# A change to a kernel

A Trainium2 kernel in raw Bass. Each change is traced through the code before it is run; then its result is given, and at the end why.

## The inputs

The reference program's inputs, by name, type and shape:

~~~text
L0_attn_x: float32 [1, 2048, 128]
L0_attn_Wq: float32 [128, 128]
L0_attn_Wk: float32 [128, 128]
L0_attn_Wv: float32 [128, 128]
L0_attn_Wo: float32 [128, 128]
L0_ffn_router_w: float32 [8, 128]
L0_ffn_gate_w: float32 [8, 352, 128]
L0_ffn_up_w: float32 [8, 352, 128]
L0_ffn_down_w: float32 [8, 128, 352]
L1_attn_w_qkv: float32 [128, 3072]
L1_attn_w_conv: float32 [16, 1, 13, 1]
L1_attn_w_fc: float32 [1024, 128]
L1_attn_b_fc: float32 [128]
L1_ffn_gate_w: float32 [8, 128]
L1_ffn_wg: float32 [8, 64, 128]
L1_ffn_wu: float32 [8, 64, 128]
L1_ffn_wd: float32 [8, 128, 64]
L1_ffn_sg: float32 [64, 128]
L1_ffn_su: float32 [64, 128]
L1_ffn_sd: float32 [128, 64]
~~~

## The kernel

This version passes the check below. Parts that the changes do not touch are left out, as marked.

~~~python
from contextlib import ExitStack
import concourse.bass as bass
from concourse import mybir
ALU = mybir.AluOpType
ACT = mybir.ActivationFunctionType
AX = mybir.AxisListType.X
F32 = mybir.dt.float32
BF16 = mybir.dt.bfloat16
I32 = mybir.dt.int32
NT = 16
NS = 32
NTS = 23
NSTRIP = 64
# ... lines 14 to 24 left out
    def wait_ge(self, name, value):
        if value > self.passed.get(name, 0):
            self.engine.wait_ge(self.sems[name], value)
            self.passed[name] = value
def e3(v):
    return v.rearrange("p (c e) -> p c e", e=8)
# ... lines 31 to 34 left out
def over(v, n):
    return v.unsqueeze(2).to_broadcast([v.shape[0], v.shape[1], n])
class Memory:
    def __init__(self, nc, ctx):
        def sb(name, words, parts=128, dt=F32):
            return ctx.enter_context(nc.sbuf_tensor(name, [parts, words], dt))
        self.xs = nc.dram_tensor("xs", (NTS * 128, 129), F32, kind="Internal").ap()
        self.ys = nc.dram_tensor("ys", (2048 + NTS * 128, 128), F32, kind="Internal").ap()
        self.xs_v = self.xs.rearrange("(t p) d -> p t d", p=128)
# ... lines 44 to 50 stand in the diff
        RB = self.RB = sb("RB", 8192)
        RC = self.RC = sb("RC", NS * 8 * 18 + 16)
        RD = self.RD = sb("RD", 4096)
        RE = self.RE = sb("RE", 4096)
        RP = self.RP = sb("RP", 6144)
        con = sb("con", 308)
        self.ident, self.sel, self.hmask = con[:, 0:128], con[:, 128:144], con[:, 144:148]
        self.ones4, self.centre = con[:, 148:180], con[:, 180:308]
        self.con = con
        self.wqk = sb("wqk", 256)
        self.wv = sb("wv", 128)
        self.wo = sb("wo", 136)
        self.won = sb("won", 128)
        self.st = sb("st", 16 * 6)
        self.mv = sb("mv", 32)
        self.sd = sb("sd", 16)
# ... lines 67 to 73 stand in the diff
        self.cst = sb("cst", 360)
        self.tri = sb("tri", 256, dt=BF16)
# ... lines 76 to 82 stand in the diff
        self.KB = RA[:, 0:8192].rearrange("p (s h k) -> p s h k", h=4, k=32)
        self.VB = RA[:, 8192:16384].rearrange("p (s g f) -> p s g f", g=4, f=32)
# ... lines 85 to 91 stand in the diff
        self.RNX = RC[:, 3392:4416]
        self.EV = [RE[:, 2064 + 512 * k:2576 + 512 * k] for k in range(2)]
        self.OTN = [RE[:, 3088 + 256 * k:3344 + 256 * k] for k in range(2)]
# ... lines 95 to 101 stand in the diff
        self.DW = RB[:, 0:3072].rearrange("p (e k n) -> p e k n", e=8, k=3)
        self.WV = RB[:, 7168:8192]
        self.MM = [RA[:, 11264 + 2048 * k:13312 + 2048 * k].rearrange("p (j c d) -> p j c d", j=4, c=4)
                   for k in range(2)]
        self.WqT = RB[0:64, 3072:5120].rearrange("p (h d) -> p h d", h=16)
        self.WkT = RB[0:64, 5120:7168].rearrange("p (h d) -> p h d", h=16)
        self.TZ = RC[:, 0:2240].rearrange("p (h n) -> p h n", h=16)
        self.WF = RC[0:64, 2240:4288].rearrange("p (h d) -> p h d", h=16)
        self.W3 = RD[:, 0:1160]
        self.D3 = RD[:, 1160:1800].rearrange("p (k n) -> p k n", k=5)
        F = RP
# ... lines 113 to 125 left out
        self.XB = RP[:, 4096 + 1536:4096 + 1568]
# ... lines 127 to 129 left out
        self.E3 = [RP[:, 2048 * k:2048 * k + 2048] for k in range(2)]
# ... lines 131 to 133 left out
        F = RP[:, 4096:6144]
# ... lines 135 to 142 left out
        self.G = RP[:, 0:512]
        self.ones_row = self.cst[0:1, 32:160]
        self.eye = self.cst[:, 160:192].unsqueeze(1).to_broadcast([128, 4, 32])
        self.sums3, self.rec3, self.nm3 = self.sc2[:, 27:31], sm[:, 1024:1028], sm[:, 1028:1032]
        self.M1 = [sm[:, 1040 + 16 * k:1056 + 16 * k] for k in range(4)]
        self.R1_ = [sm[:, 1104 + 16 * k:1120 + 16 * k] for k in range(4)]
        F = RP
        self.SG2 = [F[:, 512 + 576 * k:1088 + 576 * k] for k in range(2)]
        self.H2 = [F[:, 1664 + 576 * k:2240 + 576 * k] for k in range(2)]
# ... lines 152 to 157 stand in the diff
def strips_of(b):
    return range(3 * b, min(3 * b + 3, NSTRIP))
def cells_of(u):
# ... lines 161 to 174 stand in the diff
    return 3 * (TURNS.index((kind, k)) % 2)
def wait_turn(w, kind, k):
    n = TURNS.index((kind, k)) - 2
    if n >= 0:
        kind, k = TURNS[n]
        if kind == "set":
# ... lines 181 to 188 stand in the diff
def keys_made(w, b):
    if b == 0:
# ... lines 191 to 196 stand in the diff
    PS, ident, XNTv = m.PS, m.ident, m.XNTv
    def turn0(b):
        w.wait_ge("xn0", 4 * b + 4)
        w.wait_ge("ldc", 16)
        if b >= 2:
            w.wait_ge("ev0", b - 1)
            w.wait_ge("lx", b - 1)
        for k in range(4):
            t = e.transpose(PS[b % 2][:, 128 * k:128 * k + 128], m.XNv[:, 4 * b + k, :], ident)
        t.then_inc(S["tp0"], 1)
# ... lines 207 to 222 left out
    def values(b):
        bank = finish_banks(m, b)[2]
        w.wait_ge("ev0", b + 1)
        w.wait_ge("ldw2", 64)
        for t_ in range(16):
            for h in range(4):
                t = e.matmul(bank[32 * h:32 * h + 32, 32 * t_:32 * t_ + 32],
                             m.XNT[:, 512 * b + 32 * t_:512 * b + 32 * t_ + 32], m.wv[:, 32 * h:32 * h + 32],
                             start=True, stop=True)
        t.then_inc(S["mv"], 1)
    def expand(b):
        for z in range(2):
            bank = finish_banks(m, b)[z]
            w.wait_ge("rnw", 2 * b + z + 1)
            for k in range(4):
                t = e.matmul(bank[:, 128 * k:128 * k + 128], m.RNX[:, 512 * z + 128 * k:512 * z + 128 * k + 128], ident,
                             start=True, stop=True)
            t.then_inc(S["rnx"], 1)
    def serve(b):
        wait_turn(w, "serve", b)
        expand(b)
        values(b)
# ... lines 245 to 264 left out
    values(0)
# ... lines 266 to 275 left out
    def scores(u):
        wait_turn(w, "set", u)
        if u < 2:
            w.wait_ge("qkc", 16)
            w.wait_ge("nrm", 4)
            w.wait_ge("lx", 4)
        for i in range(3):
            for x in cells_of(u):
                g, b = x % 4, x // 4
                if i < len(strips_of(b)):
                    s, r = strips_of(b)[i], slice(32 * g, 32 * g + 32)
                    w.wait_ge("qn", 2 * (s // 16) + 2)
                    keys_made(w, s // 16)
                    w.wait_ge("qpad", 1)
# ... lines 290 to 317 stand in the diff
        w.wait_ge("evo", min(8, k + 2))
        w.wait_ge("wre", 2)
        for z in range(2):
# ... lines 321 to 337 stand in the diff
    X, PS = m.Xv, m.PS
    def norm0(b):
        f = slice(4 * b, 4 * b + 4)
        w.wait_ge(f"ldx{b}", 16)
        for c in range(4 * b, 4 * b + 4):
            e.bn_stats(m.st[:, 6 * c:6 * c + 6], X[:, c, :]).then_inc(S["bn0"], 1)
        for c in range(4 * b, 4 * b + 4):
            w.wait_ge("bn0", 4 * b + c + 1)
            e.bn_aggr(m.mv[:, 2 * c:2 * c + 2], m.st[:, 6 * c:6 * c + 6]).then_inc(S["bn0"], 1)
        w.wait_ge("bn0", 8 * b + 8)
        e.tensor_scalar(m.sd0[:, f], m.var[:, f, 1], 1e-5, None, ALU.add).then_inc(S["va"], 1)
        w.wait_ge("sq", b + 1)
        e.reciprocal(m.rs[:, f], m.sd0[:, f]).then_inc(S["rs"], 1)
        w.wait_ge("rs", b + 1)
        for c in range(4 * b, 4 * b + 4):
            e.tensor_scalar(m.XNv[:, c, :], X[:, c, :], m.mv[:, 2 * c:2 * c + 1], m.rs[:, c:c + 1],
                            ALU.subtract, ALU.mult).then_inc(S["xn0"], 1)
    def roots(b):
        f = slice(128 * b, 128 * b + 128)
# ... lines 357 to 359 left out
        e.reciprocal(m.RN[:, f], m.RN[:, f]).then_inc(S["rn"], 1)
    def normal(b):
        q = slice(128 + 512 * b, 640 + 512 * b)
        bank = finish_banks(m, b)
        w.wait_ge("qkc", 4 * b + 4)
        w.wait_ge("rnx", 2 * b + 1)
        e.tensor_tensor(m.QT[:, q], bank[0], m.QK[b][:, 0:512], ALU.mult).then_inc(S["qn"], 1)
        w.wait_ge("rnx", 2 * b + 2)
# ... lines 368 to 387 stand in the diff
    norm0(0)
    norm0(1)
    norm0(2)
    logits_in(0)
    norm0(3)
    roots(0)
    logits_in(1)
    roots(1)
    normal(0)
    w.wait_ge("qn", 2)
# ... lines 398 to 404 stand in the diff
    roots(3)
    w.wait_ge("ldr", 16)
    e.tensor_copy(m.XE[:, :, 128], m.cst[:, 320:336]).then_inc(S["xeid"], 1)
    w.wait_ge("ldt0", 16)
    e.tensor_copy(m.tri[:, :], m.trif).then_inc(S["cps"], 1)
    def biased(u):
        x = 3 * u
# ... lines 412 to 422 stand in the diff
    def normed(k):
        ev = m.EV[k % 2]
        w.wait_ge("evo", k + 1)
        e.transpose(m.TS, ev[:, 256:512]).then_inc(S["dn"], 1)
        w.wait_ge("dn", 3 * k + 1)
# ... lines 428 to 448 stand in the diff
            w.wait_ge("bn1", 2 * k + c + 1)
            e.bn_aggr(m.mv[:, 2 * c:2 * c + 2], m.st[:, 6 * c:6 * c + 6]).then_inc(S["bn1"], 1)
    for u in range(NSET):
# ... lines 452 to 470 stand in the diff
        w.wait_ge(after, value)
        e.tensor_scalar(x, m.var[:, a:b, 1], 1e-5, None, ALU.add).then_inc(S[name], 1)
        return
    w.wait_ge(name, base + k)
    if k == 1:
        e.tensor_scalar(y.bitcast(I32), x.bitcast(I32), -0.5, float(0x5f3759df), ALU.mult, ALU.add).then_inc(S[name], 1)
    elif k % 3 == 2:
        e.scalar_tensor_tensor(u, y, -0.5, x, ALU.mult, ALU.mult).then_inc(S[name], 1)
    elif k % 3 == 0:
        e.tensor_tensor(u, u, y, ALU.mult).then_inc(S[name], 1)
    else:
        e.scalar_tensor_tensor(y, u, 1.5, y, ALU.add, ALU.mult).then_inc(S[name], 1)
def attention0_scalar(e, w, S, m):
    PS = m.PS
    def root(b):
        f = slice(4 * b, 4 * b + 4)
        w.wait_ge("va", b + 1)
        e.activation(m.sd0[:, f], m.sd0[:, f], ACT.Sqrt).then_inc(S["sq"], 1)
    def turned0(b):
        w.wait_ge("tp0", b + 1)
        e.activation(m.XNT[:, 512 * b:512 * b + 512], PS[b % 2], ACT.Copy).then_inc(S["ev0"], 1)
    def projected(b, z):
        f = slice(512 * z, 512 * z + 512)
        w.wait_ge("mqk", 2 * b + z + 1)
        e.activation(m.QK[b][:, f], PS[2 + z], ACT.Copy).then_inc(S["qkc"], 1)
        if b:
            w.wait_ge("ssq", 2 * b - 1 + z)
        e.activation(m.SQ[:, f], PS[2 + z], ACT.Square).then_inc(S["qkc"], 1)
# ... lines 499 to 509 stand in the diff
    root(0)
    turned0(0)
    root(1)
    projected(0, 0)
    root(2)
    projected(0, 1)
    turned0(1)
    w.wait_ge("wrm", 1)
# ... lines 518 to 522 left out
    projected(1, 0)
    projected(1, 1)
    turned0(2)
    roots(1)
    projected(2, 0)
    projected(2, 1)
    turned0(3)
    w.wait_ge("qn", 2)
# ... lines 531 to 537 stand in the diff
    w.wait_ge("zr", 1)
    e.activation(m.RC[:, 4544:4545], m.zero[:, 0:1], ACT.Exp).then_inc(S["wexp"], 1)
# ... lines 540 to 561 stand in the diff
        w.wait_ge("rn", 2 * b + 2)
        w.wait_ge("rnx", 2 * b)
        for z in range(2):
            a = 128 * b + 64 * z
            e.tensor_copy(m.RNX[:, 512 * z:512 * z + 512].rearrange("p (h d) -> p h d", d=8),
                          over(m.RN[:, a:a + 64], 8)).then_inc(S["rnw"], 1)
    def keys(b):
        w.wait_ge("qn", 2 * b + 2)
        w.wait_ge("ldc", 16)
        for h in range(4) if b else (3,):
            e.tensor_scalar(m.KB[:, 16 * b:16 * b + 16, h, :], m.KN.rearrange("p (t k) -> p t k", k=32),
# ... lines 573 to 581 stand in the diff
        w.wait_ge("bn1", 16 * g // 2 + 8)
        e.tensor_scalar(x, m.var[:, f, 1], 1e-5, None, ALU.add).then_inc(S["np"], 1)
        w.wait_ge("np", 14 * g + 1)
        e.tensor_scalar(y.bitcast(I32), x.bitcast(I32), -0.5, float(0x5f3759df), ALU.mult, ALU.add).then_inc(S["np"], 1)
        for k in range(3):
            w.wait_ge("np", 14 * g + 4 * k + 2)
            e.tensor_tensor(u, y, y, ALU.mult).then_inc(S["np"], 1)
            w.wait_ge("np", 14 * g + 4 * k + 3)
            e.tensor_tensor(u, u, x, ALU.mult).then_inc(S["np"], 1)
            w.wait_ge("np", 14 * g + 4 * k + 4)
            e.tensor_scalar(u, u, -0.5, 1.5, ALU.mult, ALU.add).then_inc(S["np"], 1)
            w.wait_ge("np", 14 * g + 4 * k + 5)
            e.tensor_tensor(y, y, u, ALU.mult).then_inc(S["np"], 1)
        w.wait_ge("np", 14 * g + 14)
# ... lines 596 to 603 stand in the diff
def experts0_tensor(e, w, S, m):
    PS, ident = m.PS, m.ident
    onesb = m.tri[:, 128:256]
    OH = m.OH
    w.wait_ge("rt", 5)
    w.wait_ge("ad", NSET)
    w.wait_ge("cps", 1)
    for c in range(16):
# ... lines 612 to 614 left out
    for c in range(15):
        t = e.matmul(PS[3][:, 8 * c + 8:128].rearrange("p (c e) -> p c e", e=8), onesb,
                     OH[:, 8 * c:8 * c + 8].unsqueeze(1).to_broadcast([128, 15 - c, 8]),
                     start=False, stop=True, skip_group_check=True)
    t.then_inc(S["pm"], 1)
    w.wait_ge("ldw1", 48)
    for k in range(2):
        lhs, rhs = (m.WqT, m.WkT) if k == 0 else (m.WkT, m.WqT)
        for j in range(4):
            b = PS[(0, 1, 2, 5)[j]]
            w.wait_ge("me", 4 * (k - 1) + j + 1)
            for c in range(4):
                h = 4 * c + j
                t = e.matmul(b[:, 128 * c:128 * c + 128], lhs[:, h, :], rhs[:, h, :], start=True, stop=True)
# ... lines 629 to 638 left out
    def up(n):
        w.wait_ge("xe", n + 1)
        w.wait_ge("ldgu", 16)
        w.wait_ge("hh", n - 1)
        w.wait_ge("rt", 12)
        e.matmul(PS[2 + n % 2][:, 0:352], m.XT[n % 2], m.GU[:, bass.ds(regs[n], 1), 0:352], start=True, stop=True)
        e.matmul(PS[4 + n % 2][:, 0:352], m.XT[n % 2], m.GU[:, bass.ds(regs[n], 1), 352:704], start=True,
                 stop=True).then_inc(S["gu"], 1)
# ... lines 647 to 653 stand in the diff
    def down(n):
        w.wait_ge("he", n + 1)
        w.wait_ge("ye", n)
        w.wait_ge("lddw", 16)
        for k in range(3):
            t = e.matmul(PS[7][:, 0:128], m.HT[n % 2][:, 128 * k:128 * k + 128], m.DW[:, bass.ds(regs[n], 1), k, :],
                         start=k == 0, stop=k == 2)
        t.then_inc(S["dd"], 1)
# ... lines 662 to 669 left out
            down(n - 3)
    for h in range(2):
        for g in range(2 * h, 2 * h + 2):
            for d in range(4 * g, 4 * g + 4):
                w.wait_ge("xn2a", sum(APPLY[x] == "a" for x in range(d + 1)))
                w.wait_ge("xn2v", sum(APPLY[x] == "v" for x in range(d + 1)))
                t = e.transpose(PS[g][:, 128 * (d % 4):128 * (d % 4) + 128], m.XNv[:, d, :], ident)
            t.then_inc(S["tp2"], 1)
# ... lines 678 to 687 stand in the diff
    w.wait_ge("rt", 2)
    e.tensor_tensor(e3(val), e3(val), w8, ALU.mult).then_inc(S["rt"], 1)
    w.wait_ge("rt", 3)
    e.tensor_reduce(m2, e3(val), AX, ALU.max).then_inc(S["rt"], 1)
    w.wait_ge("rt", 4)
    e.tensor_tensor(e3(OH), w8, over(m2, 8), ALU.is_equal).then_inc(S["rt"], 1)
    w.wait_ge("rt", 5)
    w.wait_ge("pm", 1)
    e.tensor_tensor(val.rearrange("p (e k) -> p e k", e=8), over(PS[4][:, 0:8], 16),
                    m.cst[:, 8:24].unsqueeze(1).to_broadcast([128, 8, 16]), ALU.is_gt).then_inc(S["rt"], 1)
    w.wait_ge("rt", 6)
    e.tensor_reduce(PD, val.rearrange("p (e k) -> p e k", e=8), AX, ALU.add).then_inc(S["rt"], 1)
    w.wait_ge("rt", 7)
    e.tensor_tensor(e3(val), PD.unsqueeze(1).to_broadcast([128, 16, 8]), e3(m.cst[:, 192:320]),
                    ALU.mult).then_inc(S["rt"], 1)
    w.wait_ge("rt", 8)
    e.tensor_reduce(EB, e3(val), AX, ALU.add).then_inc(S["rt"], 1)
    w.wait_ge("rt", 9)
    w.wait_ge("pm", 2)
    e.tensor_tensor(e3(TT), e3(PS[3][:, 0:128]), EB[:, 8:16].unsqueeze(1).to_broadcast([128, 16, 8]),
                    ALU.add).then_inc(S["rt"], 1)
# ... lines 709 to 711 left out
    e.tensor_reduce(mx, e3(TT), AX, ALU.add).then_inc(S["rt"], 1)
    w.wait_ge("rt", 12)
    e.tensor_copy(m.POS[:, :], mx).then_inc(S["rt"], 1)
    ev3 = e3(m.ev8)
    e.tensor_tensor(ev3, EB[0:1, 0:8].unsqueeze(1).to_broadcast([1, NTS, 8]),
                    over(m.cst[0:1, 8:8 + NTS], 8), ALU.is_le).then_inc(S["rt"], 1)
    w.wait_ge("rt", 14)
    e.tensor_reduce(m.ends, ev3, AX, ALU.add).then_inc(S["rt"], 1)
# ... lines 720 to 723 left out
    def places(n):
# ... lines 725 to 728 left out
        e.scalar_tensor_tensor(u, v, 0.0, m.cst[:, 336 + n:336 + n + k], ALU.is_equal, ALU.mult).then_inc(S["idc"], 1)
        w.wait_ge("idc", 2 * g + 1)
        e.scalar_tensor_tensor(m.ID[:, n:n + k], v, -1.0, u, ALU.add, ALU.add).then_inc(S["idc"], 1)
# ... lines 732 to 747 left out
    def apply(d):
        w.wait_ge("nw", 11 * (d // 8 + 1))
        e.tensor_scalar(m.XNv[:, d, :], m.Xv[:, d, :], m.mv[:, 2 * d:2 * d + 1], m.rs[:, d:d + 1],
                        ALU.subtract, ALU.mult).then_inc(S["xn2v"], 1)
    def shifts(h):
        f = slice(8 * h, 8 * h + 8)
        w.wait_ge("nw", 11 * h + 11)
        e.scalar_tensor_tensor(m.nt[:, f], m.var[:, f, 0], -1.0, m.rs[:, f], ALU.mult, ALU.mult).then_inc(S["nb"], 1)
    def stat(c):
        if c < 8:
            w.wait_ge("x2", c // 4 + 1)
        else:
            w.wait_ge("x2p", c // 4 - 1)
        e.bn_stats(m.st[:, 6 * c:6 * c + 6], m.Xv[:, c, :]).then_inc(S["bs2"], 1)
    def aggregate(c):
# ... lines 763 to 771 stand in the diff
        aggregate(c)
    w.wait_ge("warm", 1)
    for k in range(11):
        newton_step(e, w, S, m, 0, 8, k, "nw", 0, "ba2", 8)
        if k < 8:
            stat(8 + k)
    shifts(0)
    for c in range(8, 16):
# ... lines 780 to 789 left out
    for g in range(4):
        w.wait_ge("ev2", g + 1)
        e.tensor_reduce(m.XB[:, 8 * g:8 * g + 8], m.XNT[:, 512 * g:512 * g + 512].rearrange("p (m l) -> p m l", l=64),
                        AX, ALU.add).then_inc(S["xb"], 1)
def experts0_scalar(e, w, S, m):
    PS = m.PS
# ... lines 796 to 822 left out
    for h in range(2):
        w.wait_ge("nb", h + 1)
        for d in range(8 * h, 8 * h + 8):
            if APPLY[d] == "a":
                e.activation(m.XNv[:, d, :], m.Xv[:, d, :], ACT.Identity, bias=m.nt[:, d:d + 1],
# ... lines 828 to 831 left out
def experts0_gpsimd(e, w, S, m):
# ... lines 833 to 837 left out
        e.indirect_dma_start(out=m.xs, out_offset=bass.IndirectOffsetOnAxis(ap=m.POS[:, c:c + 1], axis=0),
                             in_=m.XE[:, c, :], in_offset=None).then_inc(S["scat"], 16)
    w.wait_ge("ldt", 48)
    e.tensor_tensor(m.TZ[:, :, 6:134], m.TZ[:, :, 6:134], m.ident.unsqueeze(1).to_broadcast([128, 16, 128]),
                    ALU.add).then_inc(S["tz"], 1)
    for n in range(NTS):
        w.wait_ge("ye", n + 1)
        w.wait_ge("idc", 2 * (n // 4) + 2)
# ... lines 846 to 854 stand in the diff
        w.wait_ge("ldt", 48)
        e.tensor_tensor(m.Xv[:, d, :], m.Xv[:, d, :], m.bfc[:, :], ALU.add).then_inc(S["xbias"], 1)
def window(x):
    a = 116 * x if x < 17 else 1920
    lo = 0 if x == 0 else 6 if x < 17 else 58
    return a, lo, 128 if x == 17 else 122
def window_for(c):
    return min(NW - 1, max(0, -(-(128 * (c + 1) - 122) // 116)))
class Tail:
    def __init__(self, order):
        self.order, self.open, self.normed, self.ready = order, [], set(), set()
    def norms(self, g):
        self.open.append([("norm", g, k) for k in range(15)])
    def router(self, z):
        self.open.append([("router", z, k) for k in range(20)])
    def step(self, k=2):
        while self.open and k:
            if self.open[0]:
                name, g, x = self.open[0].pop(0)
                self.order.append((name, g, x))
                if name == "norm" and x >= 11:
                    self.normed.add(4 * g + x - 11)
# ... lines 877 to 880 left out
def last_stages():
    main = []
    for c in range(4):
# ... lines 884 to 889 left out
        if c:
            main.append([("values", c - 1, 0)])
    main += [[("tokens", 3, 0)], [("tokens", 3, 1)], [], [("values", 3, 0)]]
    end = len(main)
# ... lines 894 to 899 left out
    for x in range(NW + 3):
        step = []
        if x < NW:
            step.append(("scores", x, 0))
        if 1 <= x <= NW:
            step.append(("weights", x - 1, 0))
# ... lines 906 to 908 left out
    streams, ends, leads, ahead = [main, pinv, wins], [len(main), end, end + 8], [0, 0, 1], [0, 0, 0]
    coarse = []
    for n in range(len(main)):
        for k, x in enumerate(streams):
            while ahead[k] < min(len(x), (n + 1 + leads[k]) * len(x) // (ends[k] + leads[k])):
                coarse += x[ahead[k]]
                ahead[k] += 1
    order = []
    tail = Tail(order)
    def turn_norms(g, bank):
        while 4 * g + 3 not in tail.normed:
            tail.step(1)
        order.append(("norms", g, bank))
# ... lines 922 to 925 left out
    for step in coarse:
        name, c, _ = step
        if name == "finish":
            if c < 16:
                order.append(("final", c, 0))
            if 1 <= c <= 16:
                order.append(("stats", c - 1, 0))
# ... lines 933 to 943 left out
    for n in range(18):
# ... lines 945 to 948 left out
        if n <= 1:
            while ("router", n, 19) not in order:
# ... lines 951 to 959 left out
def attention1_tensor(e, w, S, m):
    PS, ident = m.PS, m.ident
    def side(k, bank, bank2):
        for j in range(4):
            t = e.matmul(PS[bank][32 * j:32 * j + 32, :], m.XB, m.MM[k][:, j, :, :], start=True, stop=True)
# ... lines 965 to 969 left out
    def heads_mm(out, lhs, rhs):
        for h in range(16):
            j, c = h % 4, h // 4
            r, f = slice(32 * j, 32 * j + 32), slice(32 * c, 32 * c + 32)
            t = e.matmul(PS[7][r, out + 32 * c:out + 32 * c + 32], lhs[r, f], rhs[r, f], start=True, stop=True)
# ... lines 975 to 985 left out
    for name, c, x in ORDER:
# ... lines 987 to 993 left out
        elif name == "pinv":
            z = m.ZZ[c % 2]
            w.wait_ge("pz", 3 + 4 * c + x)
            lhs, rhs = ((m.aT, z[:, 0:128]), (m.AZ, m.T1), (m.AZ, m.T2), (z[:, 128:256], m.T3))[x]
            heads_mm(0, lhs, rhs)
# ... lines 999 to 1013 left out
        elif name == "tokens":
            for kk in range(8 * x, 8 * x + 8):
# ... lines 1016 to 1018 left out
                t = e.matmul(PS[4][:, 128 * c:128 * c + 128], m.XNv[:, kk, :], m.E3T[c % 2][:, kk, :], start=kk == 0,
# ... lines 1020 to 1022 left out
        elif name == "values":
# ... lines 1024 to 1030 left out
        elif name == "scores":
# ... lines 1032 to 1046 left out
        elif name == "value_products":
# ... lines 1048 to 1051 left out
            for j in range(4):
                r = slice(32 * j, 32 * j + 32)
# ... lines 1054 to 1074 left out
        elif name == "norms":
            w.wait_ge("ev2", c + 4)
            for d in range(4 * c, 4 * c + 4):
                w.wait_ge("xn3", d + 1)
                t = e.transpose(PS[x][:, 128 * (d % 4):128 * (d % 4) + 128], m.XNv[:, d, :], ident)
# ... lines 1080 to 1119 left out
def attention1_vector(e, w, S, m):
    PS, sc2 = m.PS, m.sc2
    e2, a_, aT = m.e2, m.a_, m.aT
    def row(v):
        return over(v, 32)
# ... lines 1125 to 1129 left out
    e.tensor_reduce(sc2[:, 8:12], c3(e2), AX, ALU.add).then_inc(S["p0"], 1)
# ... lines 1131 to 1137 left out
    e.tensor_reduce(sc2[:, 12:16], c3(a_), AX, ALU.add).then_inc(S["p0"], 1)
    e.tensor_reduce(sc2[:, 16:20], c3(aT), AX, ALU.add).then_inc(S["p0"], 1)
    w.wait_ge("p0", 8)
    e.tensor_reduce(sc2[:, 20:22], sc2[:, 12:20].rearrange("p (z c) -> p z c", z=2), AX, ALU.max).then_inc(S["pz"], 1)
    for name, c, x in ORDER:
# ... lines 1143 to 1186 left out
        elif name == "values":
# ... lines 1188 to 1191 left out
        elif name == "scores":
# ... lines 1193 to 1198 left out
            e.tensor_tensor(heads32(m.D1[c % 4]), bv, over(m1, 32), ALU.subtract).then_inc(S["sb1"], 1)
        elif name == "weights":
            m1 = m.M1[c % 4]
            w.wait_ge("e1", c + 1)
            e.tensor_reduce(m1, heads32(m.D1[c % 4]), AX, ALU.add).then_inc(S["sum1"], 1)
# ... lines 1204 to 1210 left out
        elif name == "final":
            w.wait_ge("fm", c + 1)
            w.wait_ge("xbias", c + 1)
            e.tensor_tensor(m.Xv[:, c, :], PS[c % 4][:, 0:128], m.Xv[:, c, :], ALU.add).then_inc(S["x3"], 1)
        elif name == "stats":
            w.wait_ge("x3", c + 1)
            e.bn_stats(m.st[:, 6 * c:6 * c + 6], m.Xv[:, c, :]).then_inc(S["bs2"], 1)
        elif name == "aggregate":
            w.wait_ge("bs2", 16 + c + 1)
            e.bn_aggr(m.mv[:, 2 * c:2 * c + 2], m.st[:, 6 * c:6 * c + 6]).then_inc(S["ba2"], 1)
        elif name == "norm":
            if x < 11:
                newton_step(e, w, S, m, 4 * c, 4 * c + 4, x, "nw", 22 + 11 * c, "ba2", 20 + 4 * c)
            else:
                d = 4 * c + x - 11
                w.wait_ge("nw", 33 + 11 * c)
                e.tensor_scalar(m.XNv[:, d, :], m.Xv[:, d, :], m.mv[:, 2 * d:2 * d + 1], m.rs[:, d:d + 1],
# ... lines 1228 to 1241 left out
        elif name == "down":
            w.wait_ge("dd2", c + 1)
            e.tensor_tensor(m.Xv[:, c, :], PS[6][:, 0:128], m.Xv[:, c, :], ALU.add).then_inc(S["x4"], 1)
def router_step(e, w, S, m, z, k):
    f = slice(64 * z, 64 * z + 64)
    a, b = m.rm1[:, 8 * z:8 * z + 8], m.rm2[:, 8 * z:8 * z + 8]
    lg, pr, oh, p2, cw = m.PS[7][:, 128 + 64 * z:192 + 64 * z], m.pr[:, f], m.oh2[:, f], m.p2[:, f], m.cw[:, f]
    w8 = m.cst[:, 0:8].unsqueeze(1).to_broadcast([128, 8, 8])
    name = f"r2{z}"
    if k == 0:
        w.wait_ge("lm", 2 * z + 2)
        e.tensor_reduce(a, e3(lg), AX, ALU.max).then_inc(S[name], 1)
        return
    if k == 1:
        w.wait_ge(name, 1)
        e.tensor_tensor(e3(pr), e3(lg), over(a, 8), ALU.subtract).then_inc(S["lgr"], 1)
        return
    if k == 2:
        w.wait_ge("rexp", z + 1)
        e.tensor_reduce(a, e3(pr), AX, ALU.add).then_inc(S[name], 1)
# ... lines 1262 to 1265 left out
    elif k == 4:
        i = e.tensor_tensor(e3(pr), e3(pr), over(b, 8), ALU.mult)
    elif k == 5:
        i = e.tensor_copy(p2, pr)
    elif k in (6, 13):
        i = e.tensor_reduce(a, e3(p2), AX, ALU.max)
    elif k in (7, 14):
        i = e.tensor_tensor(e3(oh), e3(p2), over(a, 8), ALU.is_equal)
    elif k in (8, 15):
        i = e.tensor_tensor(e3(oh), e3(oh), w8, ALU.mult)
    elif k in (9, 16):
        i = e.tensor_reduce(b, e3(oh), AX, ALU.max)
    elif k in (10, 17):
        i = e.tensor_tensor(e3(oh), w8, over(b, 8), ALU.is_equal)
    elif k == 11:
        i = e.tensor_tensor(cw, oh, pr, ALU.mult)
    elif k == 12:
        i = e.scalar_tensor_tensor(p2, oh, -4.0, p2, ALU.mult, ALU.add)
    elif k == 18:
        i = e.tensor_tensor(oh, oh, pr, ALU.mult)
    else:
        i = e.tensor_tensor(cw, cw, oh, ALU.add)
    i.then_inc(S[name], 1)
def attention1_scalar(e, w, S, m):
    PS = m.PS
    def side(k, bank, bank2, dst):
        w.wait_ge("sd", 2 * k + 1)
        e.activation(m.BT[k], PS[bank], ACT.Copy, scale=1.0 / 512).then_inc(S["sde"], 1)
# ... lines 1294 to 1299 left out
    for name, c, x in ORDER:
# ... lines 1301 to 1319 left out
        elif name == "scores":
# ... lines 1321 to 1349 left out
def attention1_gpsimd(e, w, S, m):
    for name, c, x in ORDER:
        if name == "weights":
            w.wait_ge("rec", c + 1)
            w.wait_ge("cv", c - 3)
            e.tensor_tensor(heads32(m.AT[c % 4]), heads32(m.D1[c % 4]), over(m.R1_[c % 4], 32),
                            ALU.mult).then_inc(S["at1"], 1)
        elif name == "up":
# ... lines 1358 to 1360 left out
            e.tensor_tensor(hv, hv, over(m.cw[:, 8 * c:8 * c + 8], 64), ALU.mult).then_inc(S["hw2"], 1)
def loads(e, w, S, m, t):
    xv = t["x"].rearrange("(c p) d -> p c d", p=128)
    def load_x(g):
        e.dma_start(m.Xv[:, 4 * g:4 * g + 4, :], xv[:, 4 * g:4 * g + 4, :]).then_inc(S[f"ldx{g}"], 16)
# ... lines 1366 to 1376 left out
    e.dma_start(m.cst[:, :], t["cst"]).then_inc(S["ldr"], 16)
    e.dma_start(m.trif, t["tri"]).then_inc(S["ldt0"], 16)
    w.wait_ge("zr", 1)
    e.dma_start(m.xs_v, m.zero[:, :].unsqueeze(1).to_broadcast([128, NTS, 129])).then_inc(S["xsz"], 16)
    e.dma_start(m.RB[:, 0:3072], t["dw"]).then_inc(S["lddw"], 16)
    e.dma_start(m.WV, t["w1"]).then_inc(S["ldw1"], 16)
    e.dma_start(m.WqT, t["wqT"]).then_inc(S["ldw1"], 16)
    e.dma_start(m.WkT, t["wkT"]).then_inc(S["ldw1"], 16)
    e.dma_start(m.bfc[:, :], t["bfc"]).then_inc(S["ldt"], 16)
    w.wait_ge("qn", 4)
    e.dma_start(m.W3, t["w3"]).then_inc(S["ldw3"], 16)
    e.dma_start(m.RD[:, 1160:1800], t["d3"]).then_inc(S["ldw3"], 16)
    w.wait_ge("sc", 20)
    e.dma_start(m.RA[:, 0:5632], t["gu"]).then_inc(S["ldgu"], 16)
# ... lines 1391 to 1397 stand in the diff
    for g in range(GROUPS):
        n = group_size(g)
        if g >= 2:
            w.wait_ge("trx", 4 * g - 4)
            w.wait_ge("idc", 2 * g - 2)
        e.dma_start(m.XS[g % 2][:, 0:n, :], m.xs_v[:, 4 * g:4 * g + n, :]).then_inc(S[f"ldxs{g % 2}"], 16)
    for n in range(NTS - 4, NTS):
        w.wait_ge(f"yst{n % 4}", 16 * (n // 4 + 1))
    for g in range(4):
        e.dma_start(m.XNv[:, 4 * g:4 * g + 4, :], m.ys_v[:, 4 * g:4 * g + 4, :]).then_inc(S[f"gat{g}"], 16)
    a = 0
    for n in (3, 7, 11, 14, 15):
        w.wait_ge("x4", n + 1)
        e.dma_start(m.out.rearrange("(c p) d -> p c d", p=128)[:, a:n + 1, :], m.Xv[:, a:n + 1, :]).then_inc(S["out"], 16)
# ... lines 1412 to 1415 left out
        S = Sems(nc, ctx)
# ... lines 1417 to 1446 left out
def layouts(inputs):
# ... lines 1448 to 1475 left out
    cst = np.zeros((128, 360), f32)
    cst[:, 320:336] = np.arange(128)[:, None] + 128 * np.arange(16)[None] + 1
    cst[:, 336:359] = np.arange(128)[:, None] + 128 * np.arange(NTS)[None] + 2049
    e = np.arange(8)
    cst[:, 192:256] = 128.0 * (e[None] <= e[:, None]).reshape(64)
    cst[:, 256:320] = 128.0 * (e[None] < e[:, None]).reshape(64)
    cst[:, 32:160] = 1
    cst[:, 160:192] = np.arange(32)[None] == (p % 32)[:, None]
    cst[:, 0:8] = 8 - np.arange(8)
    cst[:, 8:31] = 128 * np.arange(23)
    t["cst"] = cst
# ... lines 1487 to 1515 left out
~~~

## The check

Each version is built for the chip and then run in the instruction-level simulator with its race detector on. The run must end, and the outputs must be finite and agree with the reference within bounds. A version can fail by a data race, a semaphore race, a deadlock, NaN or inf, wrong values, a read of memory that it has not written, or a refusal by the build. The simulator fills memory that was never written with NaN and refuses most reads of bytes that still belong to an earlier tile.

## Change 1, to the kernel above

~~~diff
--- before.py
+++ after.py
@@ -44,7 +44,7 @@
         self.ys_v = self.ys[0:2048, :].rearrange("(c p) d -> p c d", p=128)
         PSA = self.PSA = ctx.enter_context(nc.psum_tensor("ps", [128, 4096], F32))
         PS = self.PS = [PSA[:, 512 * i:512 * i + 512] for i in range(8)]
-        X = self.X = sb("X", 2048)
+        X = self.X = sb("X", 16 * 136)
         XN = self.XN = sb("XN", 2048)
         XNT = self.XNT = sb("XNT", 2048)
         RA = self.RA = sb("RA", 16384)
@@ -67,7 +67,6 @@
         self.sd0 = sb("sd0", 16)
         self.rs = sb("rs", 16)
         self.nt = sb("nt", 16)
-        self.LGS = sb("LGS", 128)
         sm = self.sm = sb("sm", 1320)
         self.zero = sb("zero", 129)
         self.rt = sb("rt", 8)
@@ -76,7 +75,8 @@
         self.bfc = sb("bfc", 128)
         self.POS = sb("POS", 16, dt=I32)
         self.EID = sb("EID", NTS + 1, parts=1, dt=I32)[:, 0:NTS]
-        self.Xv = X[:, :].rearrange("p (c d) -> p c d", d=128)
+        self.XL = X[:, :].rearrange("p (c d) -> p c d", d=136)
+        self.Xv, self.LGS = self.XL[:, :, 0:128], self.XL[:, :, 128:136]
         self.XNv = XN[:, :].rearrange("p (c d) -> p c d", d=128)
         self.XNTv = XNT[:, :].rearrange("p (c d) -> p c d", d=128)
         self.var = self.mv[:, :].rearrange("p (c two) -> p c two", two=2)
@@ -85,7 +85,7 @@
         self.QT = RC[:, 0:2176]
         self.BIAS = RC[:, 2176:3136]
         self.trif = RC[:, 3136:3392]
-        self.P = RP[:, 0:5760]
+        self.sets = [RP[:, 1440 * k:1440 * k + 1440] for k in range(4)] + [XN[:, 0:1440]]
         self.QK = [RD[:, 1024 * k:1024 * k + 1024] for k in range(4)]
         self.SQ = RE[:, 2064:3088]
         self.KN = sm[:, 808:1320]
@@ -95,7 +95,6 @@
         self.TS, self.RT = RE[:, 3600:3856], sm[:, 0:256]
         self.RS = sm[:, 256:288]
         self.RN = sm[:, 288:800]
-        self.LX = RC[:, 4416:4544]
         self.wrc = sm[:, 800:808]
         self.XE = RE[:, 0:16 * 129].rearrange("p (c d) -> p c d", d=129)
         self.GU = RA[:, 0:5632].rearrange("p (e n) -> p e n", e=8)
@@ -152,6 +151,10 @@
         self.HT2 = [F[:, 2816 + 640 * k:3456 + 640 * k] for k in range(2)]
         self.pr, self.oh2, self.p2, self.cw = (F[:, 4096 + 128 * k:4224 + 128 * k] for k in range(4))
         self.rm1, self.rm2 = F[:, 4608:4624], F[:, 4624:4640]
+    def cell(self, x, a, n):
+        return self.sets[x // 3 % 5][:, 480 * (x % 3) + a:480 * (x % 3) + a + n]
+    def cells(self, u, k, n):
+        return self.sets[u % 5][:, 0:480 * k].rearrange("p (k z) -> p k z", k=k)[:, :, 0:n]
 NB = 22
 NCELL = 88
 NSET = 30
@@ -161,14 +164,16 @@
     return range(3 * u, min(3 * u + 3, NCELL))
 def set_of(x):
     return x // 3
-def last_batch(m):
-    return min(8 * m + 11, NSTRIP - 1) // 3
-def ended(b):
-    return [m for m in range(8) if last_batch(m) == b]
-def ahead(b):
-    return min(NSET - 1, set_of(4 * b + 3) + 2)
+def needed(s):
+    return set_of(4 * (s // 3) + 3)
+def added_by(u):
+    return NSTRIP if u == NSET - 1 else max(0, min(NSTRIP, (9 * (u - 2) + 2) // 4))
+def last_strip(k):
+    return min(8 * k + 11, NSTRIP - 1)
+def set_before(s):
+    return next(u for u in range(NSET) if added_by(u) > s)
 def output_before(k):
-    return last_batch(k + 1) + 1 if k < 7 else NB
+    return last_strip(k + 1) + 3 if k < 6 else NSTRIP
 SERVED = {1: 1, 7: 2, 13: 3}
 TURNS = [x for u in range(NSET) for x in ([("set", u)] + ([("serve", SERVED[u])] if u in SERVED else []))]
 def turn_banks(kind, k):
@@ -181,8 +186,7 @@
             w.wait_ge("ad", k + 1)
         else:
             w.wait_ge("qn", 2 * k + 2)
-            w.wait_ge("vba", 2 * k + 2)
-            w.wait_ge("vbv", 2 * k + 2)
+            values_made(w, k)
 def finish_banks(m, b):
     k = turn_banks("serve", b) if b else 5
     return m.PS[k:k + 3]
@@ -191,6 +195,9 @@
         w.wait_ge("kbv", 2)
         w.wait_ge("kba", 1)
     w.wait_ge("kbd", 1 + 4 * b)
+def values_made(w, b):
+    w.wait_ge("vbv", 2)
+    w.wait_ge("vba", 4 * b + 2)
 def out_bank(m, k):
     return m.PS[6 + k % 2]
 def attention0_tensor(e, w, S, m):
@@ -290,28 +297,26 @@
                     t = e.matmul(PS[turn_banks("set", u) + x % 3][:, 160 * i:160 * i + 160], m.KB[r, s, :, :],
                                  m.QT[r, 32 * s:32 * s + 160], start=True, stop=True)
         t.then_inc(S["sc"], 1)
-    def pv(b):
-        w.wait_ge("exp", set_of(4 * b + 3) + 1)
-        for i, s in enumerate(strips_of(b)):
-            q, end = max(0, 32 * (s - 4)), 32 * (s + 1)
-            w.wait_ge("vba", 2 * (s // 16) + 2)
-            w.wait_ge("vbv", 2 * (s // 16) + 2)
-            while q < end:
-                k = q // 256
-                stop = min(end, 256 * (k + 1))
-                first = s == 8 * k
-                if k >= 2:
-                    w.wait_ge("evo", k - 1)
-                if k >= 3:
-                    w.wait_ge("x1", 2 * (k - 2))
-                for half, lhs in ((0, None), (1, m.ones4)):
-                    for g in range(4):
-                        x = (4 * b + g) % 12
-                        c = 480 * x + 160 * i + q - 32 * (s - 4)
-                        t = e.matmul(out_bank(m, k)[32 * g:32 * g + 32, 256 * half + q % 256:256 * half + q % 256 + stop - q],
-                                     m.VB[:, s, g, :] if half == 0 else lhs, m.P[:, c:c + stop - q],
-                                     start=first and half == 0, stop=True, skip_group_check=True)
-                q = stop
+    def pv(s):
+        q, end = max(0, 32 * (s - 4)), 32 * (s + 1)
+        w.wait_ge("exp", needed(s) + 1)
+        values_made(w, s // 16)
+        while q < end:
+            k = q // 256
+            stop = min(end, 256 * (k + 1))
+            first = s == 8 * k
+            if k >= 2:
+                w.wait_ge("evo", k - 1)
+            if k >= 3:
+                w.wait_ge("x1", k - 2)
+            for half in range(2):
+                for g in range(4):
+                    weights = m.cell(4 * (s // 3) + g, 160 * (s % 3) + q - 32 * (s - 4), stop - q)
+                    at = 256 * half + q % 256
+                    t = e.matmul(out_bank(m, k)[32 * g:32 * g + 32, at:at + stop - q],
+                                 m.ones4 if half else m.VB[:, s, g, :], weights,
+                                 start=first and half == 0, stop=True, skip_group_check=True)
+            q = stop
         t.then_inc(S["pv"], 1)
     def output(k):
         w.wait_ge("otn", k + 1)
@@ -321,17 +326,17 @@
             t = e.matmul(out_bank(m, k + 1)[:, 136 * z:136 * z + 136], m.OTN[k % 2][:, 128 * z:128 * z + 128], m.wo[:, :],
                          start=True, stop=True)
         t.then_inc(S["mwo"], 1)
-    made = 0
-    for b in range(NB):
-        while made <= ahead(b):
-            scores(made)
-            if made in SERVED:
-                serve(SERVED[made])
-            made += 1
-        for k in range(8):
-            if output_before(k) == b:
-                output(k)
-        pv(b)
+    done = 0
+    for u in range(NSET):
+        scores(u)
+        if u in SERVED:
+            serve(SERVED[u])
+        while done < added_by(u):
+            for k in range(6):
+                if output_before(k) == done:
+                    output(k)
+            pv(done)
+            done += 1
     output(6)
     output(7)
 def attention0_vector(e, w, S, m):
@@ -368,20 +373,18 @@
         if b:
             keys_made(w, b - 1)
         e.tensor_tensor(m.KN, bank[1], m.QK[b][:, 512:1024], ALU.mult).then_inc(S["qn"], 1)
-    def values(b):
-        bank = finish_banks(m, b)[2]
-        w.wait_ge("mv", b + 1)
+    def values():
+        w.wait_ge("mv", 1)
         w.wait_ge("zvb", 2)
         for h in range(2):
             r = slice(32 * h, 32 * h + 32)
-            e.tensor_copy(m.VB[r, 16 * b:16 * b + 16, :, 8 * h:8 * h + 8],
-                          bank[r, :].rearrange("p (t g d) -> p t g d", g=4, d=8)).then_inc(S["vbv"], 1)
+            e.tensor_copy(m.VB[r, 0:16, :, 8 * h:8 * h + 8], finish_banks(m, 0)[2][r, :].rearrange(
+                "p (t g d) -> p t g d", g=4, d=8)).then_inc(S["vbv"], 1)
     def logits_in(b):
         f = slice(4 * b, 4 * b + 4)
         w.wait_ge("lxm", b + 1)
         w.wait_ge("sq", b + 1)
-        e.tensor_tensor(m.LX[:, 32 * b:32 * b + 32].rearrange("p (c x) -> p c x", x=8),
-                        PS[b % 2][:, 0:32].rearrange("p (c x) -> p c x", x=8), over(m.sd0[:, f], 8),
+        e.tensor_tensor(m.LGS[:, 4 * b:4 * b + 4, :], PS[b % 2][:, 0:32].rearrange("p (c x) -> p c x", x=8), over(m.sd0[:, f], 8),
                         ALU.mult).then_inc(S["lx"], 1)
     e.memset(m.QT[:, 0:128], 0.0).then_inc(S["qpad"], 1)
     e.memset(m.RA[:, 8192:10240], 0.0).then_inc(S["zvb"], 1)
@@ -398,7 +401,7 @@
     for h in range(2):
         e.tensor_scalar(m.KB[:, 0:16, h, :], m.KN.rearrange("p (t k) -> p t k", k=32), m.hmask[:, h:h + 1], None,
                         ALU.mult).then_inc(S["kbv"], 1)
-    values(0)
+    values()
     roots(2)
     logits_in(2)
     logits_in(3)
@@ -412,11 +415,13 @@
         n, k = len(strips_of(x // 4)), len(cells_of(u))
         w.wait_ge("sc", u + 1)
         w.wait_ge("ldb", 16)
-        if x >= 10:
-            w.wait_ge("pv", (x - 10) // 4 + 1)
+        if u == 4:
+            w.wait_ge("tp0", 4)
+        if u >= 5:
+            w.wait_ge("pv", min(NSTRIP, 3 * ((x - 13) // 4) + 3))
         at = 512 * turn_banks("set", u)
         bank = m.PSA[:, at:at + 512 * k].rearrange("p (k z) -> p k z", k=k)[:, :, 0:160 * n]
-        out = m.P[:, 480 * (x % 12):480 * (x % 12) + 480 * k].rearrange("p (k z) -> p k z", k=k)[:, :, 0:160 * n]
+        out = m.cells(u, k, 160 * n)
         bias = m.BIAS[:, 160 * (x % 4):160 * (x % 4) + 160 * k].rearrange("p (k c) -> p k c", k=k)
         e.tensor_tensor(out.rearrange("p k (i c) -> p k i c", i=n), bank.rearrange("p k (i c) -> p k i c", i=n),
                         bias.unsqueeze(2).to_broadcast([128, k, n, 160]), ALU.add).then_inc(S["ad"], 1)
@@ -428,21 +433,19 @@
         e.reciprocal(m.RS.rearrange("p (j h) -> p j h", h=4),
                      m.TS.rearrange("p (j h r) -> p j h r", h=4, r=8)[:, :, :, 0]).then_inc(S["dn"], 1)
         w.wait_ge("dn", 3 * k + 2)
+        if k:
+            w.wait_ge("otn", k)
         e.transpose(m.RT, m.RS.rearrange("p (j h) -> p j h", h=4).unsqueeze(3).to_broadcast([128, 8, 4, 8])
                     ).then_inc(S["dn"], 1)
-        w.wait_ge("dn", 3 * k + 3)
-        if k >= 2:
-            w.wait_ge("mwo", k - 1)
-        e.tensor_tensor(m.OTN[k % 2], ev[:, 0:256], m.RT, ALU.mult).then_inc(S["otn"], 1)
+        if k == 7:
+            divided(e, w, S, m, 7)
     def finished(k):
-        v = out_bank(m, k + 1)[:, 0:272].rearrange("p (z d) -> p z d", z=2)
         w.wait_ge("mwo", k + 1)
-        e.tensor_tensor(X[:, 2 * k:2 * k + 2, :], v[:, :, 0:128], X[:, 2 * k:2 * k + 2, :], ALU.add).then_inc(S["x1"], 1)
         w.wait_ge("lx", 4)
-        e.tensor_tensor(m.LGS[:, 16 * k:16 * k + 16].rearrange("p (z x) -> p z x", z=2), v[:, :, 128:136],
-                        m.LX[:, 16 * k:16 * k + 16].rearrange("p (z x) -> p z x", z=2), ALU.add).then_inc(S["x1"], 1)
+        e.tensor_tensor(m.XL[:, 2 * k:2 * k + 2, :], out_bank(m, k + 1)[:, 0:272].rearrange("p (z d) -> p z d", z=2),
+                        m.XL[:, 2 * k:2 * k + 2, :], ALU.add).then_inc(S["x1"], 1)
     def stats(k):
-        w.wait_ge("x1", 2 * k + 1)
+        w.wait_ge("x1", k + 1)
         for c in (2 * k, 2 * k + 1):
             e.bn_stats(m.st[:, 6 * c:6 * c + 6], X[:, c, :]).then_inc(S["bn1"], 1)
         for c in (2 * k, 2 * k + 1):
@@ -452,19 +455,22 @@
         biased(u)
         if u in SERVED:
             normal(SERVED[u])
-            values(SERVED[u])
-        for b in range(NB - 1):
-            if ahead(b) == u:
-                for k in range(8):
-                    if output_before(k) == b:
-                        finished(k)
-                        stats(k)
-                for k in ended(b):
-                    normed(k)
+        for k in range(6):
+            if set_before(output_before(k)) == u:
+                finished(k)
+                stats(k)
+        for k in range(7):
+            if min(set_before(last_strip(k)) + 1, NSET - 1) == u:
+                normed(k)
     normed(7)
     for k in (6, 7):
         finished(k)
         stats(k)
+def divided(e, w, S, m, k):
+    w.wait_ge("dn", 3 * k + 3)
+    if k >= 2:
+        w.wait_ge("mwo", k - 1)
+    e.tensor_tensor(m.OTN[k % 2], m.EV[k % 2][:, 0:256], m.RT, ALU.mult).then_inc(S["otn"], 1)
 def newton_step(e, w, S, m, a, b, k, name, base, after, value):
     x, y, u = m.sd[:, a:b], m.rs[:, a:b], m.nt[:, a:b]
     if k == 0:
@@ -499,11 +505,11 @@
     def roots(b):
         w.wait_ge("ssq", 2 * b + 2)
         e.activation(m.RN[:, 128 * b:128 * b + 128], PS[4][:, 0:128], ACT.Sqrt).then_inc(S["nrm"], 1)
-    def values(b):
+    def values(b, heads):
         bank = finish_banks(m, b)[2]
         w.wait_ge("mv", b + 1)
         w.wait_ge("zvb", 2)
-        for h in range(2, 4):
+        for h in heads:
             r = slice(32 * h, 32 * h + 32)
             e.activation(m.VB[r, 16 * b:16 * b + 16, :, 8 * h:8 * h + 8],
                          bank[r, :].rearrange("p (t g d) -> p t g d", g=4, d=8), ACT.Copy).then_inc(S["vba"], 1)
@@ -531,7 +537,7 @@
     e.activation(m.KB[:, 0:16, 2, :], m.KN.rearrange("p (t k) -> p t k", k=32), ACT.Copy,
                  scale=m.hmask[:, 2:3]).then_inc(S["kba"], 1)
     roots(2)
-    values(0)
+    values(0, (2, 3))
     projected(3, 0)
     projected(3, 1)
     roots(3)
@@ -540,22 +546,23 @@
     def weights(u):
         x = 3 * u
         n, k = len(strips_of(x // 4)), len(cells_of(u))
-        v = m.P[:, 480 * (x % 12):480 * (x % 12) + 480 * k].rearrange("p (k z) -> p k z", k=k)[:, :, 0:160 * n]
+        v = m.cells(u, k, 160 * n)
         w.wait_ge("ad", u + 1)
         e.activation(v, v, ACT.Exp).then_inc(S["exp"], 1)
     def out(k):
-        w.wait_ge("pv", last_batch(k) + 1)
+        w.wait_ge("pv", last_strip(k) + 1)
         if k >= 2:
             w.wait_ge("otn", k - 1)
         e.activation(m.EV[k % 2], out_bank(m, k), ACT.Copy).then_inc(S["evo"], 1)
     for u in range(NSET):
         weights(u)
         if u in SERVED:
-            values(SERVED[u])
-        for b in range(NB - 1):
-            if set_of(4 * b + 3) + 1 == u:
-                for k in ended(b):
-                    out(k)
+            values(SERVED[u], (0, 1))
+        if u - 1 in SERVED:
+            values(SERVED[u - 1], (2, 3))
+        for k in range(7):
+            if set_before(last_strip(k)) - 1 == u:
+                out(k)
     out(7)
 def attention0_gpsimd(e, w, S, m):
     def wide(b):
@@ -573,9 +580,6 @@
                             m.hmask[:, h:h + 1], None, ALU.mult).then_inc(S["kbd"], 1)
     e.memset(m.zero[:, :], 0.0).then_inc(S["zr"], 1)
     e.memset(m.RA[:, 10240:16384], 0.0).then_inc(S["zvb"], 1)
-    for b in range(4):
-        wide(b)
-        keys(b)
     def norm(g):
         f = slice(4 * g, 4 * g + 4)
         x, y, u = m.sd[:, f], m.rs[:, f], m.nt[:, f]
@@ -596,8 +600,25 @@
         for c in range(4 * g, 4 * g + 4):
             e.tensor_scalar(m.XE[:, c, 0:128], m.Xv[:, c, :], m.mv[:, 2 * c:2 * c + 1], m.rs[:, c:c + 1],
                             ALU.subtract, ALU.mult).then_inc(S["xn1"], 1)
-    for g in range(4):
-        norm(g)
+    wide(0)
+    keys(0)
+    wide(1)
+    keys(1)
+    wide(2)
+    divided(e, w, S, m, 0)
+    keys(2)
+    wide(3)
+    divided(e, w, S, m, 1)
+    keys(3)
+    divided(e, w, S, m, 2)
+    divided(e, w, S, m, 3)
+    norm(0)
+    divided(e, w, S, m, 4)
+    norm(1)
+    divided(e, w, S, m, 5)
+    divided(e, w, S, m, 6)
+    norm(2)
+    norm(3)
 GROUPS = (NTS + 3) // 4
 def group_size(g):
     return min(4, NTS - 4 * g)
@@ -647,7 +668,7 @@
     def turn_hidden(n):
         w.wait_ge("hh", n + 1)
         w.wait_ge("he", n)
-        w.wait_ge("x1", 16)
+        w.wait_ge("x1", 8)
         for k in range(3):
             t = e.transpose(PS[6][:, 128 * k:128 * k + 128], m.H[n % 2][:, 128 * k:128 * k + 128], ident)
         t.then_inc(S["ht"], 1)
@@ -678,10 +699,10 @@
 APPLY = "aavavava" + "avvavvav"
 def experts0_vector(e, w, S, m):
     PS = m.PS
-    lg, w8 = e3(m.LGS[:, :]), m.cst[:, 0:8].unsqueeze(1).to_broadcast([128, 16, 8])
+    lg, w8 = m.LGS, m.cst[:, 0:8].unsqueeze(1).to_broadcast([128, 16, 8])
     val, mx, m2, OH, TT, PD, EB = m.val, m.mx, m.m2, m.OH, m.TT, m.PD, m.EB
-    w.wait_ge("x1", 16)
-    w.wait_ge("pv", NB)
+    w.wait_ge("x1", 8)
+    w.wait_ge("pv", NSTRIP)
     e.tensor_reduce(mx, lg, AX, ALU.max).then_inc(S["rt"], 1)
     w.wait_ge("rt", 1)
     e.tensor_tensor(e3(val), lg, over(mx, 8), ALU.is_equal).then_inc(S["rt"], 1)
@@ -763,9 +784,9 @@
         w.wait_ge("bs2", c + 1)
         e.bn_aggr(m.mv[:, 2 * c:2 * c + 2], m.st[:, 6 * c:6 * c + 6]).then_inc(S["ba2"], 1)
     for g in range(2):
-        f = slice(512 * g, 512 * g + 512)
+        f = slice(4 * g, 4 * g + 4)
         w.wait_ge(f"gat{g}", 16)
-        e.tensor_tensor(m.X[:, f], m.X[:, f], m.XN[:, f], ALU.add).then_inc(S["x2"], 1)
+        e.tensor_tensor(m.Xv[:, f, :], m.Xv[:, f, :], m.XNv[:, f, :], ALU.add).then_inc(S["x2"], 1)
     for c in range(8):
         stat(c)
     for c in range(8):
@@ -846,9 +867,9 @@
         e.indirect_dma_start(out=m.ys, out_offset=bass.IndirectOffsetOnAxis(ap=m.ID[:, n:n + 1], axis=0),
                              in_=m.Y[n % 4], in_offset=None).then_inc(S[f"yst{n % 4}"], 16)
     for g in range(2, 4):
-        f = slice(512 * g, 512 * g + 512)
+        f = slice(4 * g, 4 * g + 4)
         w.wait_ge(f"gat{g}", 16)
-        e.tensor_tensor(m.X[:, f], m.X[:, f], m.XN[:, f], ALU.add).then_inc(S["x2p"], 1)
+        e.tensor_tensor(m.Xv[:, f, :], m.Xv[:, f, :], m.XNv[:, f, :], ALU.add).then_inc(S["x2p"], 1)
     for d in range(16):
         w.wait_ge("xn2a", sum(APPLY[x] == "a" for x in range(d + 1)))
         w.wait_ge("xn2v", sum(APPLY[x] == "v" for x in range(d + 1)))
@@ -1391,7 +1412,7 @@
     w.wait_ge("ad", NSET)
     w.wait_ge("cps", 1)
     w.wait_ge("rnx", 8)
-    w.wait_ge("x1", 16)
+    w.wait_ge("x1", 8)
     e.dma_start(m.TZ, t["tz"]).then_inc(S["ldt"], 16)
     e.dma_start(m.WF, t["wf"]).then_inc(S["ldt"], 16)
     w.wait_ge("scat", 256)
~~~

### Trace

1. Hunks in order.
- X grows to 16*136 words and `LGS` disappears as a buffer. `XL` is [128,16,136]; `Xv` and `LGS` are its slices.
- `P` becomes `sets`: four 1440-word slots in RP plus `XN[:, 0:1440]`. `LX` goes; `cell` and `cells` are new.
- Helpers are now per strip: `needed`, `added_by`, `last_strip`, `set_before`, `output_before`. `values_made` waits `vbv` 2 and `vba` 4b+2.
- Tensor: `pv(s)` per strip, `x1` counted once per k, new main loop.
- Vector: `values()` only for b=0, `logits_in` into `LGS`, slot waits in `biased`, `divided` split off, `finished` one add.
- Scalar: `values(b, heads)`, `out` moved. GpSimd: `wide`, `keys`, `divided` and `norm` interleaved.
- Experts and loads: `x1` 16 becomes 8, `pv` NB becomes NSTRIP, the X adds become 3-D.

2. Space and shapes. X gains 128 words and LGS loses 128, so SBUF does not grow. `finished` adds PSUM [128,2,136] (columns 0:272) to `XL[:, 2k:2k+2, :]`, one PSUM input and an fp32 SBUF output. `wo` is 136 wide, so all 272 columns are written. The last 8 of each row are the logits, written by `logits_in` under `LGS` and covered by `wait_ge("lx", 4)`. The DMA of X fills `Xv` only; nothing printed reads the extra words sooner.

3. Is the XN slot free at u=4? `XNv` is read by the transposes of `turn0`, which increment `tp0` once per b; `if u == 4: w.wait_ge("tp0", 4)` covers all four. Refills of XN by DMA come after `yst`, behind the whole expert phase. Any reader of XN in left-out lines cannot be checked.

4. Slot reuse. Set u overwrites set u-5, whose last cell is 3u-13, in batch (3u-13)//4. The wait is 3*((x-13)//4)+3 strips. u=5: 3; u=14: 24; u=29: 57. That is exactly the last strip of that batch. Tensor has issued `added_by(u-1)` strips before `scores(u)`: 5, 25, 59. Each exceeds the wait.

5. Are the weights ready for `pv(s)`? It waits for `exp` needed(s)+1. The highest s after `scores(u)` is about (9u-20)/4, giving a cell at most 3u-4, set u-2. At u=29, strip 63 needs set 29, and `weights(29)` needs only `ad` 30, hence `pv` 57. No cycle. `cell` gives for s=0, q=0 offset 128, length 32; for s=63, 160 columns from 0. Both stay within 160 per strip.

6. Output schedule. set_before(last_strip(k)) for k=0..6 is 8, 11, 15, 18, 22, 25, 29. So `out` runs on scalar after sets 7, 10, 14, 17, 21, 24, 28, and `normed` on vector after 9, 12, 16, 19, 23, 26, 29. `output(k)` stands before strip 8k+22, at tensor sets 12, 16, 20, 23, 27, 29, and `finished` at the same sets.

7. Does scalar block itself at `out(0)`? At u=7 it waits `pv` 12; strip 11 follows `scores(8)`, which needs `ad` 8 (the turn two before is set 7). That needs nothing later from scalar. `scores(9)` needs serve 2, `vba` 10, which comes from `values(2, (2, 3))` after `weights(8)`; `out(0)` does not depend on `scores(9)`. At set 14 the second half of values(3) precedes `out(2)`. `vba` counts 2, then 4 and 6 for b=1: 4b+2 is right.

8. Can `out(6)` at u=28 starve `weights(29)`? It waits `pv` 60. Strip 59 follows `scores(29)` and needs `exp` 27, already given. `output(5)` before strip 62 needs `evo` 7, satisfied by `out(6)`, and `otn` 6. Strip 63 then gets `exp` 30. It closes.

9. GpSimd order. `wide(2)` precedes `divided(0)`, so `expand(2)` at set 7 has `rnw`. `divided(0)` needs `dn` 3 from vector set 9; `keys(2)` next, needed by `scores(13)` (strip 32, cell 40). `wide(3)` follows, before `expand(3)` at 13. `divided(1)` needs vector set 12, then `keys(3)`, needed at set 21. `norm(0)` needs `bn1` 8 from `stats(1)` at 16; `divided(4)` needs set 23 and serves `output(4)` at 27. `norm(1)` needs `bn1` 16 from vector 23; `divided(5)` needs 26 and serves `output(5)`. Each producer comes before its consumer blocks.

10. Does moving the multiply to GpSimd leave RT, EV or OTN unguarded? RT: the next transpose waits `otn` k. EV: `out(k)` waits `otn` k-1, so `divided(k-2)` has completed. OTN: `mwo` k-1. GpSimd learns of EV through `dn`, since vector waited `evo` first. All operands are SBUF, as the Trainium skill's PSUM page requires for GpSimd. For k=7 vector waits `otn` 7 before its own increment, so the two incrementing engines are ordered and no wait has two candidates.

11. Banks 6 and 7. `output(j)` writes the bank of chunk j+1, whose last strip is 8j+19, after `evo` j+2. Chunk j+3 starts in that bank at strip 8j+24, behind `x1` j+1 (k-2). Strip 8k is alone in starting chunk k, and half 1 uses start=False; the PSUM page says `first_mm` clears the bank over the quadrants written, so half 1 overwrites, then later strips accumulate. `output(7)` reuses the bank of `output(5)` with no `x1` wait, a suspicion; `otn` 8 comes from vector after `stats(5)` waited `x1` 6, so it is ordered.

12. Could vector wait for strips that need its own later `finished`? biased(20) wants 36 strips, output(2) comes before 38; biased(23) wants 45 against 46; biased(27) wants 54 against 54, strips 0..53 only; biased(22) wants 42 with strip 40 needing `x1` 3, given at set 20. None is circular.

13. Experts: `x1` now totals 8 and every printed wait says 8. `pv` totals 64; RP scratch is written after `pv` 64. `lg` is a [128,16,8] view, matching `e3(val)`.

14. Weighing: no fault was found. The riskiest access is the XN slot, closed by `tp0` 4 and the strip count in `biased`; next the GpSimd interleave, closed by the `otn` and `dn` counts. What remains is left-out uses of X, P or XN. The forecast is a pass.

Verdict before the run: it passes the check (chance of passing: 87 in 100).

### Result

The version passed the check. It also gave the right result on a Trainium2 chip.

## Why change 1 passed

A near version deadlocked:

~~~text
DeadlockException: Deadlock detected!
simulate(): machine quiescent with 18 timeline(s) still parked — deadlock:
  core 0 I-1605: parked on SemWait { wait: SyncWait { sync_type: semaphore, id: 160, ant_name: Some("s_otn"), wait_mode: sem_ge_imm, wait_value: Some(7), wait_reg: None }, receive_overhead_ns: 12 }
  core 0 I-4721: parked on SemWait { wait: SyncWait { sync_type: semaphore, id: 223, ant_name: Some("s_dn"), wait_mode: sem_ge_imm, wait_value: Some(22), wait_reg: None }, receive_overhead_ns: 7 }
[cut]
~~~

From that version to this one:

~~~diff
--- before.py
+++ after.py
@@ -461,5 +461,5 @@
                 stats(k)
         for k in range(7):
-            if set_before(last_strip(k)) + 1 == u:
+            if min(set_before(last_strip(k)) + 1, NSET - 1) == u:
                 normed(k)
     normed(7)
~~~

The fragile place is the last trip of vector's loop. `last_strip(6)` is 59 and `added_by(28)` is also 59, so `set_before(59)` is 29, the last value of `range(NSET)`. Adding one gives 30, a trip that never comes. `min(set_before(last_strip(k)) + 1, NSET - 1)` brings it back to 29, so `normed(6)` runs before the trailing `normed(7)`.

The near version lacks only that `min`. There `normed(0)` to `normed(5)` bring `dn` to 18. `normed(7)` adds one, giving 19, and then stops at `w.wait_ge("dn", 3 * k + 1)`, which is 22. The message shows exactly `s_dn` with value 22. GpSimd's `divided(6)` needs `dn` 21, so the seventh `otn` never comes. The parked `s_otn` wait for 7 is likely tensor's `output(6)`, through `w.wait_ge("otn", k + 1)`.

In this version scalar's `out(6)` runs at set 28 and waits for `pv` 60, which strip 59 gives after `scores(29)`. `normed(6)` at set 29 then finds `evo` 7, `dn` reaches 21, and `normed(7)` continues. The deciding rule comes from the code: absolute semaphore counts require each `normed(k)` to be emitted once, in order. The message confirms it.

The trace in hindsight. The forecast was right. Step 6 decided it: it counted the `normed` sets as 9, 12, 16, 19, 23, 26, 29, and the last is correct only through the clamp, which the step does not name. Step 8 closed the `out(6)` wait at `pv` 60, step 9 the GpSimd order, and step 12 the `pv` waits against the `output` calls. Recounted, these hold. Step 3 left uses of XN in left-out lines open, and step 14 those of X, P or XN; for the simulated run, the pass settles them. The chip's right result is a separate run that agrees.

To carry over. When a software-pipelined schedule emits work by matching a computed trip number against the loop index, evaluate that number for every item, and check that the last one plus its lag still falls inside the loop; later absolute semaphore waits count on it.
